# Two layers: scan mixer, ternary FFN, block-masked linear and low-rank FFN

A Trainium2 kernel in raw Bass, and a series of changes to it. Each change is traced through the code, then its result is given.

The kernel runs 1024 tokens as two blocks of four 128-row tiles, and every compute engine walks the step list `order` in program order. The tensor engine accumulates into eight PSUM banks, which `place_psum` hands out in turns: `wait_full` waits for a bank's result, and `wait_bank` waits until the previous tenant is read. Most operands are split into a high half, written by a copy or cast, and a low half, the remainder, and `three_passes` multiplies two such operands. `overlay` gives two groups of SBUF tiles the same base address, so second-layer tiles replace first-layer ones once those are done with, and weights stream through `NSTAGE` slots of `stage`. Semaphores order the engines; the Trainium skill's page "TensorE: Matmul & The Clock Gate" states that matmuls start and complete in program order, so a full signal covers all earlier tensor-engine reads.

## The inputs

The reference program's inputs, by name, type and shape:

~~~text
L0_attn_x: float32 [4, 256, 512]
L0_attn_Win: float32 [64, 512]
L0_attn_bin: float32 [64]
L0_attn_ln1_w: float32 [4, 64]
L0_attn_ln1_b: float32 [4, 64]
L0_attn_phz_re: float32 [4, 64]
L0_attn_phz_im: float32 [4, 64]
L0_attn_lc_re: float32 [4, 64]
L0_attn_lc_im: float32 [4, 64]
L0_attn_sc_lin: float32 [4, 64]
L0_attn_ln2_w: float32 [4, 64]
L0_attn_ln2_b: float32 [4, 64]
L0_attn_W1: float32 [4, 256, 64]
L0_attn_b1: float32 [4, 256]
L0_attn_W2: float32 [4, 64, 256]
L0_attn_b2: float32 [4, 64]
L0_attn_lnl_w: float32 [64]
L0_attn_lnl_b: float32 [64]
L0_attn_Wout: float32 [512, 64]
L0_attn_bout: float32 [512]
L0_ffn_gate_t: int32 [1792, 512]
L0_ffn_up_t: int32 [1792, 512]
L0_ffn_down_t: int32 [512, 1792]
L0_ffn_gate_s: float32 [1792]
L0_ffn_up_s: float32 [1792]
L0_ffn_down_s: float32 [512]
L1_attn_mask: int32 [512, 512]
L1_attn_weight: float32 [512, 512]
L1_attn_bias: float32 [512]
L1_ffn_U1: float32 [512, 128]
L1_ffn_V1: float32 [128, 2752]
L1_ffn_U2: float32 [1376, 128]
L1_ffn_V2: float32 [128, 512]
L1_ffn_b1: float32 [2752]
L1_ffn_b2: float32 [512]
~~~

## The kernel

This version passes the check below. Parts that the changes do not touch are left out, as marked.

~~~python
from contextlib import ExitStack
import concourse.bass as bass
from concourse import mybir
F32 = mybir.dt.float32
F16 = mybir.dt.float16
BF16 = mybir.dt.bfloat16
I32 = mybir.dt.int32
ALU = mybir.AluOpType
ACT = mybir.ActivationFunctionType
AX = mybir.AxisListType
P = 128
NTOK, D = 1024, 512
NBLK = 2
BT = NTOK // NBLK
TPB = BT // P
KT = D // P
SEQ = 256
SPB = BT // SEQ
DEPTH, DIM, DFF = 4, 64, 256
FH = DFF // P
FF = 1792
FT = FF // P
INTER, RANK = 1376, 128
IT = -(-INTER // P)
MB = 32
QUAD = 32
ROWPARTS = 3
HSCALE = DIM
EPS = 1e-5
FIRST_LOADS = 4
NSTAGE = 5
UNITS = 3
FIRST = 2
RING = 6
DPIECES = 4
EARLY = (("ident", P), ("sign", 1), ("gate_s", FT), ("up_s", FT), ("re", DEPTH), ("im", DEPTH),
         ("lc_p", DEPTH), ("lc_q", DEPTH), ("scl", DEPTH), ("ln1_w", DEPTH), ("ln1_b", DEPTH),
         ("ln2_w", DEPTH), ("ln2_b", DEPTH), ("lnl_w", 1), ("lnl_b", 1), ("b1", DEPTH * FH),
         ("fb_gate", IT), ("fb_up", IT))
LATE = (("win", KT * DIM), ("w2", DEPTH * FH * DIM), ("twocentre", DIM), ("blockones", P))
def columns(parts):
    at, n = {}, 0
    for name, width in parts:
        at[name] = n
        n += width
    return at, n
EARLY_AT, N_EARLY = columns(EARLY)
LATE_AT, N_LATE = columns(LATE)
def chunks_of(total):
    return [(c, min(c + D, total)) for c in range(0, total, D)]
V1_CHUNKS = chunks_of(2 * INTER)
U2_CHUNKS = chunks_of(IT * RANK)
def dense_order():
# ... lines 54 to 56 left out
            dense += [("gate", b, f), ("up", b, f)]
        for t in range(TPB):
            dense += [("down", b, t, q) for q in range(DPIECES)]
    dense.insert(U1_AT, ("u1", 0))
    dense += [("hidden", 0, i) for i in range(IT)]
    dense += [("attn", 0, 0), ("hidden_end", 0), ("attn", 0, 1), ("zcopy", 0), ("attn", 0, 2),
              ("out", 0, 0), ("out", 0, 1), ("attn", 0, 3), ("u1", 1), ("out", 0, 2), ("out", 0, 3)]
    hidden = [("hidden", 1, i) for i in range(IT)]
    dense += hidden[:2] + [("attn", 1, 0)] + hidden[2:]
    dense += [("attn", 1, 1), ("hidden_end", 1), ("attn", 1, 2), ("zcopy", 1), ("attn", 1, 3)]
    dense += [("out", 1, t) for t in range(TPB)]
    return dense
def chain(b):
    jobs = [[("win", b), ("ln", b)], [("scale", b)]]
    for l in range(DEPTH):
        jobs += [[("t1", b, l)], [("scan", b, l)], [("zhigh", b, l)], [("zlow", b, l)], [("z", b, l), ("ln", b)],
                 [("scale", b)], [("t3", b, l)], [("low", b, l)], [("w1", b, l)], [("wlow", b, l)],
                 [("w2", b, l), ("ln", b)], [("scale", b)]]
    return jobs + [[("tf", b)], [("low", b, DEPTH)], [("wo", b, 0), ("wo", b, 1)], [("wo", b, 2), ("wo", b, 3)]]
def norm_big(layer, b):
    return ([[("stats", layer, b, t)] for t in range(TPB)] + [[("root", layer, b, 0, TPB)]]
            + [[("norm", layer, b, t)] for t in range(TPB)])
# ... lines 79 to 81 left out
    def place(slots, jobs):
        assert len(slots) == len(jobs)
        for at, job in zip(slots, jobs):
            after[int(at)].append((at, job))
# ... lines 86 to 116 left out
PROLOGUE = (("xt", 0), ("load", 1), ("seed", 0), ("stats", 0), ("root", 0), ("load", 0), ("stats", 1), ("stats", 2),
# ... lines 118 to 122 left out
ACT_NORMS = (3,)
FIRST_DVE = TPB - len(ACT_NORMS)
WORK = {"gate": 4096, "up": 4096, "first": 2048, "down": 1792, "xt": 1024, "yt": 1024, "t1": 1024, "t3": 1024,
        "tf": 1024, "win": 4400, "z": 800, "w1": 2048, "w2": 2600, "wo": 1024, "u1": 6144, "hidden": 4608,
        "hidden_end": 4608, "attn": 6144, "out": 1536}
DRAIN = 2800
EARLY_GROWTHS = 4
WARM = 15
ROOTN = 16
GROWTHS = SEQ.bit_length() - 1
LAG = 3
CODE_LOADS = (("gate", 2, 6), ("up", 2, 6), ("gate", 6, 14), ("up", 6, 14), ("down", 0, 7), ("down", 7, 14))
U1_AT = 85
LOAD_AT = (0, 0, 0, 5.9)
GROW_AT = (0, 0, 0, 1.5, 1.5, 1.5)
LN_AT = (1.9, 2.8, 3.3, 4.2, 6.4, 10.4, 10.8, 12.3, 13)
TABLE_AT = (7.6, 14.9, 24.8, 52.7)
XT_AT = (12.1, 12.4, 13.8, 14.7)
PREP_AT = (0.2, 0.6, 0.8, 0.8)
W1_AT = (15.2, 28.4)
W2_AT = (16.3,)
WOUT_AT = (23.9,)
XBIAS_AT = (18, 43.6)
MASK_AT = (40.7, 45.2, 58, 60.7, 76.7)
# ... lines 147 to 149 left out
CHAIN_AT = ((4.4, 7.4, 9.2, 9.2, 11.1, 11.7, 12.8, 13.6, 15.9, 16.2, 17.4, 18.8, 20, 22.4, 24.9, 24.9, 24.9, 27.2, 29.5, 31.5, 33, 34.5, 35.3, 35.5, 37.2, 40, 41.4, 42.6, 42.9, 42.9, 44.7, 45.9, 47, 47, 49.5, 49.8, 52.1, 53.1, 55.3, 55.3, 57.2, 57.4, 58.8, 60.2, 61.2, 61.2, 64.7, 65.1, 68.3, 68.3, 72.2, 73.7, 74.8, 74.8), (16.3, 18.4, 19.7, 20.6, 20.8, 21.2, 24.8, 26.5, 29.2, 29.3, 31.6, 32.7, 33.4, 34.7, 35.3, 37, 37.5, 38.4, 40, 40.8, 42.8, 42.8, 44.1, 44.1, 46, 48.8, 49.2, 49.7, 50.2, 50.4, 52.1, 53.4, 55.5, 55.7, 58.6, 58.6, 60.4, 62.8, 63, 64.5, 65.6, 65.6, 68.4, 70.6, 72.9, 73.8, 76.6, 76.8, 78, 79.6, 81, 81.6, 84.7, 84.7))
WMASK_AT = (73.4, 87.3, 87.3, 87.9)
W_AT = (83.9, 91.8, 92.2, 94.3)
LN1_AT = ((75.1, 77.7, 77.7, 78.2, 78.7, 80.8, 81.6, 81.6, 81.6, 82.6, 82.6, 82.8, 82.8), (86.7, 95.6, 96.7, 100.9, 101, 101.9, 101.9, 101.9, 103.2, 103.3, 104.8, 104.8, 105.1))
YBIAS_AT = ((102, 108.4, 108.8, 108.8), (111.6, 118.7, 120.2, 123.2))
V2_AT = (96.7,)
def place_psum(order):
# ... lines 157 to 160 left out
    def free_at(key):
        kind, b, *rest = (*key, 0)[:4] if len(key) > 1 else (*key, 0)
        last = {"t1": ("zlow", b, *rest[:1]), "t3": ("low", b, *rest[:1]), "tf": ("low", b, DEPTH),
                "w1": ("wlow", b, *rest[:1]), "attn": ("out", b, *rest[:1]),
                "down": ("down", b, *rest[:1], DPIECES - 1), "hgate": ("hidden", b, *rest[:1]), "xt": ("xl", b, *rest[:1]),
                "hup": ("hidden", b, *rest[:1])}.get(kind, key)
        return begins.get(last, 0) + WORK.get(last[0], 0) + DRAIN
    where, turns, free = {}, [0] * (RING + 2), [0] * RING
    def take(key, bank=None):
        if bank is None:
            bank = min(range(RING), key=lambda i: (free[i], i))
            free[bank] = free_at(key)
        turns[bank] += 1
        where[key] = (bank, turns[bank])
# ... lines 175 to 178 left out
    for step in order:
# ... lines 180 to 191 left out
                take((*step, half))
        elif kind == "hidden":
            take(("hgate", *step[1:]))
            take(("hup", *step[1:]))
        elif kind == "attn":
            take(step, RING + 1 if step[2] == 0 else None)
            if step == ("attn", NBLK - 1, TPB - 1):
                take(("tail",))
        elif kind == "hidden_end":
            take(("zsum", step[1]), RING)
    return where
def two_layers(nc: bass.Bass, x, gate, up, down, mask, weight, v1, u2, u1, v2, params, params2, wide64,
               rows, rows64, out):
    order = build_order()
# ... lines 206 to 212 left out
    with ExitStack() as ctx:
        def sb(name, shape, dt=F32, at=ctx):
            return at.enter_context(nc.sbuf_tensor(name, shape, dt))
        def sem(name):
            return ctx.enter_context(nc.semaphore(name))
        def overlay(first, second):
            size = lambda group: sum(w * (2 if dt == F16 else 4) for _, w, dt in group)
            small, large = sorted((first, second), key=size)
            with ExitStack() as s:
                tiles = {n: s.enter_context(nc.sbuf_tensor(n, [P, w], dt)) for n, w, dt in small}
            tiles |= {n: ctx.enter_context(nc.sbuf_tensor(n, [P, w], dt)) for n, w, dt in large}
            return tiles
        X = sb("X", [P, NTOK // P, D])
        XN = sb("XN", [P, TPB, D])
# ... lines 227 to 230 left out
        ones = sb("ones", [P, P], BF16)
        bc = sb("bc", [P, 2, D])
        rowp = sb("rowp", [P, DEPTH + 1, DIM], BF16)
        centre16 = sb("centre16", [P, DIM], F16)
        r0 = overlay([("xh0", KT * BT, F16), ("xl0", KT * BT, F16), ("winp", 2 * KT * DIM, F16),
                      ("w2p", 2 * DEPTH * FH * DIM, F16)],
                     [("yh0", KT * BT, F16), ("yl0", KT * BT, F16)])
        r5 = overlay([("xh1", KT * BT, F16), ("xl1", KT * BT, F16)], [("U2h", IT * RANK, F16)])
        r6 = overlay([(f"xs{b}", BT, F16) for b in range(NBLK)], [("ph", BT, F16)])
        xs = [r6[f"xs{b}"][:] for b in range(NBLK)]
        r1 = overlay([("gatew", FT * D, F16), ("upw", FT * D, F16)],
                     [("V1h", FT * D, F16), ("V1l", FT * D, F16)])
        r2 = overlay([("hidh", FT * BT, F16), ("hidl", FT * BT, F16)],
                     [("yh1", KT * BT, F16), ("yl1", KT * BT, F16),
                      ("acth", UNITS * BT, F16), ("actl", UNITS * BT, F16)])
        r3 = overlay([("downw", FT * D, F16)],
                     [("V2h", D, F16), ("V2l", D, F16), ("zh", BT, F16), ("zl", BT, F16),
                      ("bias", 2 * D, F32)])
        U2l = sb("U2l", [P, IT * RANK], F16)
        mini = []
        for b in range(NBLK):
            mini += [(f"lno{b}", TPB * P, F32), (f"sh{b}", BT, F16), (f"sl{b}", BT, F16),
                     (f"yffh{b}", FH * BT, F16), (f"yffl{b}", FH * BT, F16)]
        r4 = overlay(mini + [("rot", DEPTH * SEQ, F32), ("rot_t", 2 * SEQ, F32),
                             ("fine", DEPTH * 2 * (ROOTN + 1), F32), ("coarse", DEPTH * 2 * (ROOTN + 1), F32),
                             ("turned", 2 * DEPTH * ROOTN, F32), ("prod", DEPTH * 2 * ROOTN, F32)],
                     [("Wh", KT * D, F16), ("Wl", KT * D, F16)])
        U1h, U1l = sb("U1h", [P, KT * RANK], F16), sb("U1l", [P, KT * RANK], F16)
        silu = sb("silu", [P, UNITS, BT])
        hid = sb("hid", [P, UNITS, BT])
        tmp = sb("tmp", [P, D])
        plow = sb("plow", [P, BT], F16)
        st = sb("st", [P, TPB, 6])
        nmr = sb("nmr", [P, 2, TPB])
        mv = sb("mv", [P, TPB, 2])
        sq = [sb(f"sq{b}", [P, TPB, DIM + 1]) for b in range(NBLK)]
        wsum = sb("wsum", [P, DEPTH * FH])
        var = [sb(f"var{i}", [P, TPB]) for i in range(NBLK + 1)]
# ... lines 269 to 300 left out
        def col(name, i=0, n=1):
            tile, at = (early, EARLY_AT[name]) if name in EARLY_AT else (late, LATE_AT[name])
            return tile[:, at + i:at + i + n]
# ... lines 304 to 306 left out
        DOWN_S, BOUT = range(2)
        bias = tile(r3, "bias", 2)
        banks = [ctx.enter_context(nc.psum_tensor(f"bank{i}", [P, D], F32)) for i in range(RING + 2)]
# ... lines 310 to 339 left out
        centre_ready = sem("centre_ready")
        scan_done = [sem(f"scan_done{b}") for b in range(NBLK)]
        scan_hi = [sem(f"scan_hi{b}") for b in range(NBLK)]
        ff_exact = [sem(f"ff_exact{b}") for b in range(NBLK)]
        p_hi, p_lo, z_hi, z_lo = sem("p_hi"), sem("p_lo"), sem("z_hi"), sem("z_lo")
        out_ready, out_done, last_done, x0_in = sem("out_ready"), sem("out_done"), sem("last_done"), sem("x0_in")
        last_ready = sem("last_ready")
        down_read = sem("down_read")
        wo_added = [sem(f"wo_added{b}") for b in range(NBLK)]
        act_used = sem("act_used")
        low_ready = [sem(f"low_ready{b}") for b in range(NBLK)]
        first_act, offset_ready = sem("first_act"), sem("offset_ready")
        xn_act, nmr_ready, neg_ready = sem("xn_act"), sem("nmr_ready"), sem("neg_ready")
# ... lines 353 to 357 left out
        def wait_full(eng, key):
            bank, turn = psum_at[key]
            eng.wait_ge(full[bank], turn)
        def released(key):
            kind, b, *rest = key if len(key) > 1 else (*key, 0)
            at = b * TPB + (rest[0] if rest else 0) + 1
            return {
                "xt": lambda: (xt_lo, at),
                "yt": lambda: (yt_lo, at),
                "t1": lambda: (z_ready[b], rest[0] + 1),
                "t3": lambda: (low_ready[b], rest[0] + 1),
                "tf": lambda: (low_ready[b], DEPTH + 1),
                "w1": lambda: (ff_ready[b], FH * rest[0] + rest[1] + 1),
                "wo": lambda: (wo_added[b], rest[0] + 1),
                "gate": lambda: (silu_ready, unit(b, rest[0]) + 1),
                "up": lambda: (hid_ready, unit(b, rest[0]) + 1),
                "down": lambda: (down_read, at),
                "maskones": lambda: (mask_on, 1),
                "u1": lambda: (p_lo, b + 1),
                "hgate": lambda: (silu_ready, unit1(b, rest[0]) + 1),
                "hup": lambda: (hid_ready, unit1(b, rest[0]) + 1),
                "zsum": lambda: (z_lo, b + 1),
                "attn": lambda: (out_ready, at),
            }[kind]()
        tenant = {v: k for k, v in psum_at.items()}
        def wait_bank(pe, key):
            bank, turn = psum_at[key]
            if turn > 1:
                pe.wait_ge(*released(tenant[bank, turn - 1]))
        def bank_of(key):
            return banks[psum_at[key][0]]
        def halves(key):
            if key == ("attn", NBLK - 1, TPB - 1):
                return [(key, slice(0, D // 2)), (("tail",), slice(D // 2, D))]
            return [(key, slice(0, D))]
        def full_of(key):
            return full[psum_at[key][0]]
        def landed(eng, cast):
            n = casts.index(cast)
            eng.wait_ge(stage_in[n % NSTAGE], 16 * (n // NSTAGE + 1))
        def wait_codes(eng, *cast):
            for by in codes_ready:
                if cast in ternary[by]:
                    eng.wait_ge(codes_ready[by], ternary[by].index(cast) + 1)
            for i, (kind, first, end) in enumerate(CODE_LOADS):
                if kind == cast[0] and first <= cast[1] < end:
                    eng.wait_ge(codes_in[i], 16)
        def slot(cast):
            return casts.index(cast) % NSTAGE
        def chunk_range(kind, i):
            c0, c1 = {"V1": V1_CHUNKS, "U2": U2_CHUNKS}[kind][i] if kind in ("V1", "U2") else \
                (i * D, (i + 1) * D)
            return c0, c1
        def unit(b, f):
            return b * FT + f
        def unit1(b, i):
            return NBLK * FT + b * IT + i
        rows_of = lambda i: min(P, INTER - i * P)
        ln_count = 2 * DEPTH + 1
        def outer(eng, l, part, work):
            n = [P, ROOTN, ROOTN]
            dst = rot[:, l, :].rearrange("p (a c) -> p a c", a=ROOTN)
            tmp_ = rot_t[:, work, :].rearrange("p (a c) -> p a c", a=ROOTN)
            if part == 2:
                return eng.tensor_tensor(dst, dst, tmp_, ALU.add)
            return eng.tensor_tensor(tmp_ if part else dst, turned[:, part, l, :].unsqueeze(2).to_broadcast(n),
                                     fine[:, l, 0:ROOTN, part].unsqueeze(1).to_broadcast(n), ALU.mult)
        block = ctx.enter_context(nc.Block())
        @block.sync
        def _(sp):
            def load(n):
                kind, i = casts[n]
                if n >= NSTAGE:
                    before = casts[n - NSTAGE]
                    if before[0] in codes:
                        wait_codes(sp, *before)
                    elif before in general:
                        sp.wait_ge(part_lo, general.index(before) + 1)
                    elif before in small:
                        sp.wait_ge(small_lo, small.index(before) + 1)
                    else:
                        sp.wait_ge(masked, before[1] + 1)
                if kind in ("V1", "U2", "W1", "Wout"):
                    c0, c1 = chunk_range(kind, i)
                    at = DEPTH * DFF if kind == "Wout" else 0
                    src = {"V1": v1, "U2": u2}.get(kind, wide64)[:, at + c0:at + c1]
                elif kind in ("U1", "V2"):
                    src, c0, c1 = (u1 if kind == "U1" else v2), 0, D
                else:
                    src, c0, c1 = source[kind][i], 0, D
                dst = stage[:, n % NSTAGE, 0:c1 - c0]
                if kind not in ("gate", "up", "down", "mask"):
                    dst = dst.bitcast(F32)
                sp.dma_start(dst, src).then_inc(stage_in[n % NSTAGE], 16)
            sp.dma_start(X[:, 0, 0:D // 2], x[0][:, 0:D // 2]).then_inc(x_in[0], 16)
            for t in range(1, TPB):
                sp.dma_start(X[:, t, :], x[t]).then_inc(x_in[t], 16)
            for n in range(FIRST_LOADS):
                load(n)
            sp.dma_start(tmp[:, 0:(DEPTH + 1) * DIM], rows64[0].partition_broadcast(P)).then_inc(row64_in, 16)
            sp.dma_start(late[:], params2).then_inc(late_in, 16)
            for t in range(TPB, 2 * TPB):
                sp.dma_start(X[:, t, :], x[t]).then_inc(x_in[t], 16)
            sp.wait_ge(codes_in[0], 16)
            for n in range(FIRST_LOADS, NSTAGE):
                load(n)
            sp.dma_start(bc[:], rows[0:2].partition_broadcast(P)).then_inc(bc_in, 16)
            for n in range(NSTAGE, len(casts)):
                load(n)
            wait_full(sp, ("down", 1, TPB - 1))
            sp.dma_start(bias, rows[2:4].partition_broadcast(P)).then_inc(bias_in, 16)
            for t in range(NTOK // P - 1):
                sp.wait_ge(out_ready, t + 1)
                sp.dma_start(out[t], X[:, t, :]).then_inc(out_done, 16)
            sp.wait_ge(last_ready, 1)
            sp.dma_start(out[NTOK // P - 1][:, 0:D // 2], X[:, NTOK // P - 1, 0:D // 2]).then_inc(out_done, 16)
            sp.wait_ge(out_done, 16 * (NTOK // P))
            sp.wait_ge(last_done, 16)
        @block.tensor
        def _(pe):
            def transpose_tile(key, ready, count):
                wait_bank(pe, key)
                pe.wait_ge(ready, count)
                for k in range(KT):
                    mm = pe.transpose(bank_of(key)[:, k * P:(k + 1) * P],
                                      XN[:, key[2], k * P:(k + 1) * P], ident)
                mm.then_inc(full_of(key), 1)
            def three_passes(dst, lhs, rhs, first, last):
                pe.matmul(dst, lhs[0], rhs[0], start=first, stop=False)
                pe.matmul(dst, lhs[0], rhs[1], start=False, stop=False)
                return pe.matmul(dst, lhs[1], rhs[0], start=False, stop=last)
            def low_rank_down(b, i):
                n = unit1(b, i)
                pe.wait_ge(hid_lo, n + 1)
                if i == 0:
                    if b == 0:
                        pe.wait_ge(part_lo, general.index(("U2", 0)) + 1)
                        pe.wait_ge(ln_ready[0], ln_count)
                    else:
                        pe.wait_ge(z_lo, 1)
                if b == 0 and i * RANK // D > 0:
                    pe.wait_ge(part_lo, general.index(("U2", i * RANK // D)) + 1)
                K, c = rows_of(i), slice(i * RANK, (i + 1) * RANK)
                mm = three_passes(banks[RING][:], [w[0:K, c] for w in split["U2"]],
                                  [a[0:K, n % UNITS, :] for a in (acth, actl)], i == 0, i == IT - 1)
                return mm.then_inc(full[RING] if i == IT - 1 else act_used, 1)
            def add_row(b, i, first):
                n = ROWPARTS * QUAD
                pe.matmul(hrow[b], ones[0:n, :], rowp[0:n, i:i + 1, :].to_broadcast([n, TPB, DIM]),
                          start=first, stop=False, skip_group_check=True)
            def gate_up(key, c, f):
                kind, b = key[0:2]
                for k in range(KT):
                    w = codes[kind][:, f, k * P:(k + 1) * P]
                    pe.matmul(bank_of(key)[:, c], w, xh[b][:, k, c], start=(k == 0), stop=False)
                    mm = pe.matmul(bank_of(key)[:, c], w, xl[b][:, k, c], start=False, stop=(k == KT - 1))
                return mm
            def constants():
                pe.matmul(banks[0][:], ones[:], ones[:, 0:1].to_broadcast([P, D]), start=True, stop=True)
# ... lines 517 to 520 left out
            for step in order:
# ... lines 522 to 548 left out
                elif kind in ("t1", "t3", "tf"):
# ... lines 550 to 554 left out
                    for t in range(TPB):
                        mm = pe.transpose(bank_of(step)[0:n, t * P:(t + 1) * P], lno[b][:, t, 0:n], ident)
                    mm.then_inc(full_of(step), 1)
                elif kind == "z":
                    _, b, l = step
# ... lines 560 to 589 left out
                elif kind == "wo":
# ... lines 591 to 596 left out
                    pe.matmul(bank_of(step)[:], xs[b][:, c], Woutl[:], start=False,
                              stop=True).then_inc(full_of(step), 1)
                elif kind == "first":
                    _, t, f = step
                    pe.wait_ge(xt_lo, t + 1)
                    for kind in ("gate", "up"):
                        wait_codes(pe, kind, f)
                        mm = gate_up((kind, 0, f), slice(t * P, (t + 1) * P), f)
                        if t == TPB - 1:
                            mm.then_inc(full_of((kind, 0, f)), 1)
                elif kind in ("gate", "up") and (step[1] > 0 or step[2] >= FIRST):
                    _, b, f = step
                    wait_bank(pe, step)
                    wait_codes(pe, kind, f)
                    pe.wait_ge(xt_lo, TPB * (b + 1))
                    gate_up(step, slice(0, BT), f).then_inc(full_of(step), 1)
                elif kind == "down":
                    _, b, t, q = step
# ... lines 615 to 618 left out
                    for f in range(edges[q], edges[q + 1]):
                        if t == 0:
                            wait_codes(pe, "down", f)
                            pe.wait_ge(hid_lo, unit(b, f) + 1)
                        for part in (hidh, hidl):
                            mm = pe.matmul(bank_of(key)[:], part[:, f, t * P:(t + 1) * P],
                                           codes["down"][:, f, :], start=(f == 0 and part is hidh),
                                           stop=(f == FT - 1 and part is hidl))
                    if q == DPIECES - 1:
                        mm.then_inc(full_of(key), 1)
                elif kind == "maskones":
                    wait_bank(pe, step)
                    pe.wait_ge(masked, KT)
                    pe.matmul(bank_of(step)[:, 0:KT * D // MB], col("blockones", 0, P), msum[:],
                              start=True, stop=True).then_inc(full_of(step), 1)
                elif kind == "u1":
                    b = step[1]
                    wait_bank(pe, step)
                    pe.wait_ge(yt_lo, TPB * (b + 1))
                    pe.wait_ge(part_lo, general.index(("U1", 0)) + 1)
                    for k in range(KT):
                        c = slice(k * RANK, (k + 1) * RANK)
                        mm = three_passes(bank_of(step)[:], [w[:, c] for w in split["U1"]],
                                          [yh[b][:, k, :], yl[b][:, k, :]], k == 0, k == KT - 1)
                    mm.then_inc(full_of(step), 1)
                elif kind == "hidden":
                    _, b, i = step
                    if i == 0:
                        pe.wait_ge(p_lo, b + 1)
                    if b == 0:
                        pe.wait_ge(part_lo, general.index(("V1", (INTER + i * P + rows_of(i) - 1) // D)) + 1)
                    for key, off in ((("hgate", b, i), 0), (("hup", b, i), INTER)):
                        wait_bank(pe, key)
                        c = slice(off + i * P, off + i * P + rows_of(i))
                        three_passes(bank_of(key)[0:rows_of(i), :], [w[:, c] for w in split["V1"]],
                                     [ph, pl], True, True).then_inc(full_of(key), 1)
                    if i >= LAG:
                        low_rank_down(b, i - LAG)
# ... lines 657 to 660 left out
                elif kind == "attn":
                    _, b, t = step
                    wait_bank(pe, step)
                    if b == 0:
                        pe.wait_ge(part_lo, general.index(("w", KT - 1)) + 1)
                    if (b, t) == (0, 0):
                        pe.wait_ge(ln_ready[1], ln_count)
                    c = slice(t * P, (t + 1) * P)
                    if b * TPB + t == NTOK // P - 1:
                        wait_bank(pe, ("tail",))
                    for key, n in halves(step):
                        for k in range(KT):
                            three_passes(bank_of(key)[:, n], [yh[b][:, k, c], yl[b][:, k, c]],
                                         [Wh[:, k, n], Wl[:, k, n]], k == 0, False)
                elif kind == "out":
                    _, b, t = step
                    pe.wait_ge(z_lo, b + 1)
                    pe.wait_ge(part_lo, general.index(("V2", 0)) + 1)
                    c = slice(t * P, (t + 1) * P)
                    for key, n in halves(("attn", b, t)):
                        three_passes(bank_of(key)[:, n], [zh[:, c], zl[:, c]], [w[:, n] for w in split["V2"]],
                                     False, True).then_inc(full_of(key), 1)
        @block.scalar
        def _(act):
            def hidden_hi(n):
                act.wait_ge(hid_ready, n + 1)
                if n < NBLK * FT:
                    if n == FT:
                        wait_full(act, ("down", 0, TPB - 1))
                    act.activation(hidh[:, n % FT, :], hid[:, n % UNITS, :], ACT.Copy).then_inc(hid_hi, 1)
                else:
                    b, i = divmod(n - NBLK * FT, IT)
                    K = rows_of(i)
                    if i >= UNITS:
                        act.wait_ge(act_used, b * (IT - 1) + i - UNITS + 1)
                    act.activation(acth[0:K, n % UNITS, :], hid[0:K, n % UNITS, :],
                                   ACT.Copy).then_inc(hid_hi, 1)
# ... lines 698 to 703 left out
            for step in order:
# ... lines 705 to 716 left out
                elif kind == "xt":
# ... lines 718 to 720 left out
                    c = slice(t * P, (t + 1) * P)
                    act.activation(xh[b][:, :, c], src, ACT.Copy).then_inc(xt_hi, 1)
                elif kind == "winparts":
                    act.wait_ge(late_in, 16)
# ... lines 725 to 738 left out
                elif kind == "yt":
                    _, b, t = step
                    wait_full(act, step)
                    src = bank_of(step)[:].rearrange("p (k n) -> p k n", k=KT)
                    act.activation(yh[b][:, :, t * P:(t + 1) * P], src, ACT.Copy).then_inc(yt_hi, 1)
                elif kind == "ln":
                    b = step[1]
# ... lines 746 to 776 left out
                elif kind == "gate":
                    _, b, f = step
                    n = unit(b, f)
                    if n >= UNITS:
                        act.wait_ge(hid_ready, n - UNITS + 1)
                    wait_full(act, step)
                    act.activation(silu[:, n % UNITS, :], bank_of(step)[:], ACT.Silu,
# ... lines 784 to 788 left out
                elif kind == "u1":
                    wait_full(act, step)
                    act.activation(ph, bank_of(step)[:], ACT.Copy).then_inc(p_hi, 1)
                elif kind == "hidden":
                    _, b, i = step
                    n = unit1(b, i)
                    K = rows_of(i)
                    act.wait_ge(hid_ready, n - UNITS + 1)
                    wait_full(act, ("hgate", b, i))
                    act.activation(silu[0:K, n % UNITS, :], bank_of(("hgate", b, i))[0:K, :], ACT.Silu,
# ... lines 799 to 801 left out
                elif kind == "hidden_end":
                    hidden_hi(unit1(step[1], IT - 1))
                elif kind == "zcopy":
                    wait_full(act, ("zsum", step[1]))
                    act.activation(zh, banks[RING][:], ACT.Copy).then_inc(z_hi, 1)
            last = NTOK // P - 1
            act.wait_ge(last_ready, 2)
            act.dma_start(out[last][:, D // 2:D], X[:, last, D // 2:D]).then_inc(last_done, 16)
        @block.vector
        def _(dve):
            counts = {}
            def emit(ins, signal=dve_chain, hold=True):
                counts[id(signal)] = counts.get(id(signal), 0) + 1
                ins.then_inc(signal, 1)
                if hold:
                    dve.wait_ge(signal, counts[id(signal)])
            def less_mean(rows, total, signal=dve_chain):
                emit(dve.tensor_reduce(total, rows, AX.X, ALU.add))
                emit(dve.scalar_tensor_tensor(out=rows, in0=rows, scalar=float(HSCALE),
                                              in1=total.unsqueeze(2).to_broadcast(list(rows.shape)),
                                              op0=ALU.mult, op1=ALU.subtract), signal)
            emit(dve.memset(ones[:], 1.0 / QUAD), ones_ready)
            mini_norms = [0] * NBLK
            for step in order:
# ... lines 826 to 844 left out
                elif kind == "norm":
                    _, layer, b, t = step
                    n = b * TPB + t
                    if (layer, b) == (0, 1) or ((layer, b) == (0, 0) and t in ACT_NORMS):
                        continue
                    dve.wait_ge(root_ready[NBLK], t + 1 if (layer, b) == (0, 0) else
                                TPB + layer * NBLK + b)
                    before = layer * NBLK + b - 1
                    if before >= 0:
                        wait_full(dve, ("yt" if before >= NBLK else "xt", before % NBLK, t))
                    emit(dve.tensor_scalar(XN[:, t, :], X[:, n, :], mv[:, t, 0:1], root[NBLK][:, t:t + 1],
                                           ALU.subtract, ALU.mult), xn_ready)
# ... lines 857 to 866 left out
                    emit(dve.tensor_tensor(xl[b][:, :, c], src, xh[b][:, :, c], ALU.subtract), xt_lo)
                elif kind == "yt":
                    _, b, t = step
                    dve.wait_ge(yt_hi, b * TPB + t + 1)
                    c = slice(t * P, (t + 1) * P)
                    src = bank_of(step)[:].rearrange("p (k n) -> p k n", k=KT)
                    emit(dve.tensor_tensor(yl[b][:, :, c], src, yh[b][:, :, c],
                                           ALU.subtract), yt_lo)
                elif kind == "table" and step[1] == 0:
                    dve.wait_ge(tables_ready, 1)
                    for part in range(3):
                        emit(outer(dve, 0, part, 0), hold=part > 0)
                elif kind == "rows":
# ... lines 880 to 926 left out
                elif kind == "low":
                    b = step[1]
                    dve.wait_ge(y_ready[b], 2 * step[2] + 2 if step[2] < DEPTH else 2 * DEPTH + 1)
                    exact = bank_of(("t3", b, step[2]) if step[2] < DEPTH else ("tf", b))[0:DIM, :]
                    emit(dve.tensor_tensor(xs[b][DIM:P, :], exact, xs[b][0:DIM, :], ALU.subtract), low_ready[b])
# ... lines 932 to 965 left out
                elif kind == "cast" and step[1:] not in ternary["act"]:
# ... lines 967 to 974 left out
                        emit(dve.tensor_reduce(msum[:, i * nb:(i + 1) * nb],
                                               src.rearrange("p (a n) -> p a n", n=MB), AX.X, ALU.add),
                             masked)
                    else:
                        src = src.bitcast(F32)
                        if what == "V1":
                            wait_full(dve, ("up", 1, i))
                        if what == "U2":
                            wait_full(dve, ("up", 1, FT - 1))
                        if what == "V2":
                            wait_full(dve, ("down", 1, TPB - 1))
                        if what == "w":
                            dve.wait_ge(w_masked, i + 1)
# ... lines 988 to 993 left out
                elif kind == "up":
                    _, b, f = step
                    n = unit(b, f)
                    if n >= UNITS:
                        dve.wait_ge(hid_lo, n - UNITS + 1)
                    dve.wait_ge(silu_ready, n + 1)
                    wait_full(dve, step)
# ... lines 1001 to 1017 left out
                    wait_full(dve, step)
                    dve.wait_ge(x_biased, TPB * (b + 1))
                    emit(dve.scalar_tensor_tensor(out=X[:, n, :], in0=bank_of(step)[:], scalar=1.0 / HSCALE,
                                                  in1=X[:, n, :], op0=ALU.mult, op1=ALU.add), wo_added[b])
                elif kind == "u1":
                    dve.wait_ge(p_hi, step[1] + 1)
                    emit(dve.tensor_tensor(pl, bank_of(step)[:], ph, ALU.subtract), p_lo)
                elif kind == "hidden":
                    _, b, i = step
                    n = unit1(b, i)
                    K = rows_of(i)
                    key = ("hup", b, i)
                    dve.wait_ge(hid_lo, n - UNITS + 1)
                    dve.wait_ge(silu_ready, n + 1)
                    wait_full(dve, key)
                    emit(dve.scalar_tensor_tensor(out=hid[0:K, n % UNITS, :], in0=bank_of(key)[0:K, :],
                                                  scalar=col("fb_up", i)[0:K, :],
                                                  in1=silu[0:K, n % UNITS, :],
                                                  op0=ALU.add, op1=ALU.mult), hid_ready)
                elif kind == "zcopy":
                    dve.wait_ge(z_hi, step[1] + 1)
                    emit(dve.tensor_tensor(zl, banks[RING][:], zh, ALU.subtract), z_lo)
                elif kind == "out":
                    _, b, t = step
                    n = b * TPB + t
                    dve.wait_ge(y_biased, n + 1)
                    for key, c in halves(("attn", b, t)):
                        wait_full(dve, key)
                        emit(dve.tensor_tensor(X[:, n, c], X[:, n, c], bank_of(key)[:, c], ALU.add),
                             last_ready if n == NTOK // P - 1 else out_ready)
        @block.gpsimd
        def _(pool):
            done = [0]
            def link(ins):
                done[0] += 1
                ins.then_inc(pool_chain, 1)
                pool.wait_ge(pool_chain, done[0])
# ... lines 1055 to 1062 left out
            def inverse_root(i, t=0, n=TPB):
                rooted[i] += 1
                pool.wait_ge(var_ready[i], rooted[i])
                pool.tensor_tensor(root[i][:, t:t + n], var[i][:, t:t + n], powers[:, 0, t:t + n],
                                   ALU.pow).then_inc(root_ready[i], 1)
            for step in order:
# ... lines 1069 to 1133 left out
                elif kind == "xbias":
# ... lines 1135 to 1140 left out
                    for t in range(TPB):
# ... lines 1142 to 1144 left out
                        pool.tensor_tensor(X[:, n, :], X[:, n, :], bc[:, BOUT, :],
                                           ALU.add).then_inc(x_biased, 1)
                elif kind == "ybias":
                    n = step[1] * TPB + step[2]
# ... lines 1149 to 1151 left out
                    pool.wait_ge(xn_ready, FIRST_DVE + n + 1)
                    pool.tensor_tensor(X[:, n, :], X[:, n, :], bias[:, 0, :], ALU.add).then_inc(y_biased, 1)
                elif kind == "up":
                    n = unit(step[1], step[2])
                    pool.wait_ge(hid_hi, n + 1)
                    pool.tensor_tensor(hidl[:, n % FT, :], hid[:, n % UNITS, :], hidh[:, n % FT, :],
                                       ALU.subtract).then_inc(hid_lo, 1)
                elif kind == "hidden":
                    n = unit1(step[1], step[2])
                    K = rows_of(step[2])
                    pool.wait_ge(hid_hi, n + 1)
                    pool.tensor_tensor(actl[0:K, n % UNITS, :], hid[0:K, n % UNITS, :],
                                       acth[0:K, n % UNITS, :], ALU.subtract).then_inc(hid_lo, 1)
                elif kind == "wmask":
                    cast, nb = ("w", step[1]), D // MB
                    landed(pool, cast)
                    pool.wait_ge(mask_on, 1)
                    on = m01[:, cast[1] * nb:(cast[1] + 1) * nb].unsqueeze(2).to_broadcast([P, nb, MB])
                    blocks = stage[:, slot(cast), :].bitcast(F32).rearrange("p (a n) -> p a n", n=MB)
                    pool.tensor_tensor(blocks, blocks, on, ALU.mult).then_inc(w_masked, 1)
                elif kind == "cast" and step[1:] in general:
                    n = general.index(step[1:])
                    c0, c1 = chunk_range(*step[1:])
                    hi, lo = split[step[1]]
                    pool.wait_ge(part_hi, n + 1)
                    pool.tensor_tensor(lo[:, c0:c1], stage[:, slot(step[1:]), 0:c1 - c0].bitcast(F32),
                                       hi[:, c0:c1], ALU.subtract).then_inc(part_lo, 1)
def kernel(**inputs):
    import numpy as np
    import concourse.bacc as bacc
    from concourse.bass_utils import run_bass_kernel_spmd
    a = {k: np.asarray(v) for k, v in inputs.items()}
    A = {k[8:]: v for k, v in a.items() if k.startswith("L0_attn_")}
    tern = {k[7:]: v for k, v in a.items() if k.startswith("L0_ffn_")}
    low = {k[7:]: v for k, v in a.items() if k.startswith("L1_ffn_")}
    def tiles(m, n):
        return np.ascontiguousarray(m.reshape(n, P).T)
    def both(m):
        return np.concatenate([m.T, m.T])
    def inter(m):
        padded = np.zeros(IT * P, m.dtype)
        padded[:INTER] = m
        return tiles(padded, IT)
# ... lines 1195 to 1214 left out
    def codes_in(m):
        return m.reshape(FT, P, KT, P).transpose(0, 3, 2, 1).reshape(FT, P, D)
    arrays = {
# ... lines 1218 to 1228 left out
        "wide64": np.tile(np.concatenate([A["W1"].transpose(2, 0, 1).reshape(DIM, DEPTH * DFF),
# ... lines 1230 to 1235 left out
    for name, value in arrays.items():
        value = np.ascontiguousarray(value)
        feeds[f"in_{name}"] = value
        args.append(nc.dram_tensor(f"in_{name}", value.shape, mybir.dt.from_np(value.dtype),
                                   kind="ExternalInput").ap())
    out = nc.dram_tensor("out_x", (NTOK // P, P, D), F32, kind="ExternalOutput").ap()
# ... lines 1242 to 1245 left out
~~~

## The check

Each version is built for the chip and then run in the instruction-level simulator with its race detector on. The run must end, and the outputs must be finite and agree with the reference within bounds. A version can fail by a data race (a PSUM bank conflict among them), a semaphore race, a deadlock, NaN or inf, wrong values, a read of memory that it has not written, or a refusal by the build. The simulator fills memory that was never written with NaN and refuses most reads of bytes that still belong to an earlier tile.

## Change 1, to the kernel above

~~~diff
--- before.py
+++ after.py
@@ -2,6 +2,7 @@
 import concourse.bass as bass
 from concourse import mybir
 F32 = mybir.dt.float32
+F32R = mybir.dt.float32r
 F16 = mybir.dt.float16
 BF16 = mybir.dt.bfloat16
 I32 = mybir.dt.int32
@@ -195,8 +196,6 @@
             take(("hup", *step[1:]))
         elif kind == "attn":
             take(step, RING + 1 if step[2] == 0 else None)
-            if step == ("attn", NBLK - 1, TPB - 1):
-                take(("tail",))
         elif kind == "hidden_end":
             take(("zsum", step[1]), RING)
     return where
@@ -343,7 +342,6 @@
         ff_exact = [sem(f"ff_exact{b}") for b in range(NBLK)]
         p_hi, p_lo, z_hi, z_lo = sem("p_hi"), sem("p_lo"), sem("z_hi"), sem("z_lo")
         out_ready, out_done, last_done, x0_in = sem("out_ready"), sem("out_done"), sem("last_done"), sem("x0_in")
-        last_ready = sem("last_ready")
         down_read = sem("down_read")
         wo_added = [sem(f"wo_added{b}") for b in range(NBLK)]
         act_used = sem("act_used")
@@ -386,10 +384,6 @@
                 pe.wait_ge(*released(tenant[bank, turn - 1]))
         def bank_of(key):
             return banks[psum_at[key][0]]
-        def halves(key):
-            if key == ("attn", NBLK - 1, TPB - 1):
-                return [(key, slice(0, D // 2)), (("tail",), slice(D // 2, D))]
-            return [(key, slice(0, D))]
         def full_of(key):
             return full[psum_at[key][0]]
         def landed(eng, cast):
@@ -466,11 +460,10 @@
                 load(n)
             wait_full(sp, ("down", 1, TPB - 1))
             sp.dma_start(bias, rows[2:4].partition_broadcast(P)).then_inc(bias_in, 16)
-            for t in range(NTOK // P - 1):
+            for t in range(NTOK // P):
                 sp.wait_ge(out_ready, t + 1)
-                sp.dma_start(out[t], X[:, t, :]).then_inc(out_done, 16)
-            sp.wait_ge(last_ready, 1)
-            sp.dma_start(out[NTOK // P - 1][:, 0:D // 2], X[:, NTOK // P - 1, 0:D // 2]).then_inc(out_done, 16)
+                c = slice(0, D // 2) if t == NTOK // P - 1 else slice(0, D)
+                sp.dma_start(out[t][:, c], X[:, t, c]).then_inc(out_done, 16)
             sp.wait_ge(out_done, 16 * (NTOK // P))
             sp.wait_ge(last_done, 16)
         @block.tensor
@@ -666,20 +659,17 @@
                     if (b, t) == (0, 0):
                         pe.wait_ge(ln_ready[1], ln_count)
                     c = slice(t * P, (t + 1) * P)
-                    if b * TPB + t == NTOK // P - 1:
-                        wait_bank(pe, ("tail",))
-                    for key, n in halves(step):
-                        for k in range(KT):
-                            three_passes(bank_of(key)[:, n], [yh[b][:, k, c], yl[b][:, k, c]],
-                                         [Wh[:, k, n], Wl[:, k, n]], k == 0, False)
+                    for k in range(KT):
+                        three_passes(bank_of(step)[:], [yh[b][:, k, c], yl[b][:, k, c]],
+                                     [Wh[:, k, :], Wl[:, k, :]], k == 0, False)
                 elif kind == "out":
                     _, b, t = step
                     pe.wait_ge(z_lo, b + 1)
                     pe.wait_ge(part_lo, general.index(("V2", 0)) + 1)
                     c = slice(t * P, (t + 1) * P)
-                    for key, n in halves(("attn", b, t)):
-                        three_passes(bank_of(key)[:, n], [zh[:, c], zl[:, c]], [w[:, n] for w in split["V2"]],
-                                     False, True).then_inc(full_of(key), 1)
+                    key = ("attn", b, t)
+                    three_passes(bank_of(key)[:], [zh[:, c], zl[:, c]], split["V2"],
+                                 False, True).then_inc(full_of(key), 1)
         @block.scalar
         def _(act):
             def hidden_hi(n):
@@ -805,7 +795,7 @@
                     wait_full(act, ("zsum", step[1]))
                     act.activation(zh, banks[RING][:], ACT.Copy).then_inc(z_hi, 1)
             last = NTOK // P - 1
-            act.wait_ge(last_ready, 2)
+            act.wait_ge(out_ready, last + 1)
             act.dma_start(out[last][:, D // 2:D], X[:, last, D // 2:D]).then_inc(last_done, 16)
         @block.vector
         def _(dve):
@@ -1041,10 +1031,9 @@
                     _, b, t = step
                     n = b * TPB + t
                     dve.wait_ge(y_biased, n + 1)
-                    for key, c in halves(("attn", b, t)):
-                        wait_full(dve, key)
-                        emit(dve.tensor_tensor(X[:, n, c], X[:, n, c], bank_of(key)[:, c], ALU.add),
-                             last_ready if n == NTOK // P - 1 else out_ready)
+                    wait_full(dve, ("attn", b, t))
+                    emit(dve.tensor_tensor(X[:, n, :], X[:, n, :], bank_of(("attn", b, t))[:],
+                                           ALU.add), out_ready)
         @block.gpsimd
         def _(pool):
             done = [0]
~~~

The change drops the ("tail",) bank, last_ready and halves, so the last token tile is accumulated in one bank, added by one vector instruction signalled on out_ready, and stored in two halves by two queues. Two things are to be checked: whether out_ready reaches last + 1 only after all of the last tile of X is written, and whether every bank's turns stay matched to its waits without ("tail",).

`emit` attaches one increment to each vector instruction, and each `("out", b, t)` step now issues one `dve.tensor_tensor(X[:, n, :], ...)` on `out_ready`. Tiles 0 to 7 give counts 1 to 8, and `hold` makes the vector queue wait for each count before it goes on. The eighth increment therefore belongs to the instruction that writes all 512 columns of tile 7. SP's last trip waits for `t + 1` = 8 and stores columns 0 to 255; the scalar queue waits for `last + 1` = 8 and stores 256 to 511. SP's eight stores add 128 to `out_done`, as its wait asks, and `last_done` gets its 16.

The key `("tail",)` had one `take`, one `wait_bank` and one full signal from the second half. All three go together. `("attn", 1, 3)` keeps one `take`, one `wait_bank` and one `then_inc(full_of(key), 1)`, met by one `wait_full`. Its 512 fp32 columns fill one `[P, D]` bank; `k == 0` starts the group and the `out` passes stop it. Turns and signals stay equal.

Verdict: it passes the check.

Result: the version passed the check.

## Change 2, on top of change 1

~~~diff
--- before.py
+++ after.py
@@ -233,19 +233,19 @@
         centre16 = sb("centre16", [P, DIM], F16)
         r0 = overlay([("xh0", KT * BT, F16), ("xl0", KT * BT, F16), ("winp", 2 * KT * DIM, F16),
                       ("w2p", 2 * DEPTH * FH * DIM, F16)],
-                     [("yh0", KT * BT, F16), ("yl0", KT * BT, F16)])
-        r5 = overlay([("xh1", KT * BT, F16), ("xl1", KT * BT, F16)], [("U2h", IT * RANK, F16)])
-        r6 = overlay([(f"xs{b}", BT, F16) for b in range(NBLK)], [("ph", BT, F16)])
+                     [("yh0", KT * BT, F32R), ("yl0", KT * BT, F32R)])
+        r5 = overlay([("xh1", KT * BT, F16), ("xl1", KT * BT, F16)], [("U2h", IT * RANK, F32R)])
+        r6 = overlay([(f"xs{b}", BT, F16) for b in range(NBLK)], [("ph", BT, F32R)])
         xs = [r6[f"xs{b}"][:] for b in range(NBLK)]
         r1 = overlay([("gatew", FT * D, F16), ("upw", FT * D, F16)],
-                     [("V1h", FT * D, F16), ("V1l", FT * D, F16)])
+                     [("V1h", FT * D // 2, F32R), ("V1l", FT * D // 2, F32R)])
         r2 = overlay([("hidh", FT * BT, F16), ("hidl", FT * BT, F16)],
-                     [("yh1", KT * BT, F16), ("yl1", KT * BT, F16),
-                      ("acth", UNITS * BT, F16), ("actl", UNITS * BT, F16)])
+                     [("yh1", KT * BT, F32R), ("yl1", KT * BT, F32R),
+                      ("acth", UNITS * BT, F32R), ("actl", UNITS * BT, F32R)])
         r3 = overlay([("downw", FT * D, F16)],
-                     [("V2h", D, F16), ("V2l", D, F16), ("zh", BT, F16), ("zl", BT, F16),
+                     [("V2h", D, F32R), ("V2l", D, F32R), ("zh", BT, F32R), ("zl", BT, F32R),
                       ("bias", 2 * D, F32)])
-        U2l = sb("U2l", [P, IT * RANK], F16)
+        U2l = sb("U2l", [P, IT * RANK], F32R)
         mini = []
         for b in range(NBLK):
             mini += [(f"lno{b}", TPB * P, F32), (f"sh{b}", BT, F16), (f"sl{b}", BT, F16),
@@ -253,12 +253,12 @@
         r4 = overlay(mini + [("rot", DEPTH * SEQ, F32), ("rot_t", 2 * SEQ, F32),
                              ("fine", DEPTH * 2 * (ROOTN + 1), F32), ("coarse", DEPTH * 2 * (ROOTN + 1), F32),
                              ("turned", 2 * DEPTH * ROOTN, F32), ("prod", DEPTH * 2 * ROOTN, F32)],
-                     [("Wh", KT * D, F16), ("Wl", KT * D, F16)])
-        U1h, U1l = sb("U1h", [P, KT * RANK], F16), sb("U1l", [P, KT * RANK], F16)
+                     [("Wh", KT * D, F32R), ("Wl", KT * D, F32R)])
+        U1h, U1l = sb("U1h", [P, KT * RANK], F32R), sb("U1l", [P, KT * RANK], F32R)
         silu = sb("silu", [P, UNITS, BT])
         hid = sb("hid", [P, UNITS, BT])
         tmp = sb("tmp", [P, D])
-        plow = sb("plow", [P, BT], F16)
+        plow = sb("plow", [P, BT], F32R)
         st = sb("st", [P, TPB, 6])
         nmr = sb("nmr", [P, 2, TPB])
         mv = sb("mv", [P, TPB, 2])
@@ -860,7 +860,7 @@
                     dve.wait_ge(yt_hi, b * TPB + t + 1)
                     c = slice(t * P, (t + 1) * P)
                     src = bank_of(step)[:].rearrange("p (k n) -> p k n", k=KT)
-                    emit(dve.tensor_tensor(yl[b][:, :, c], src, yh[b][:, :, c],
+                    emit(dve.tensor_tensor(yl[b][:, :, c], src, yh[b][:, :, c].bitcast(F32),
                                            ALU.subtract), yt_lo)
                 elif kind == "table" and step[1] == 0:
                     dve.wait_ge(tables_ready, 1)
@@ -968,7 +968,7 @@
                     else:
                         src = src.bitcast(F32)
                         if what == "V1":
-                            wait_full(dve, ("up", 1, i))
+                            wait_full(dve, ("up", 1, 2 * i + 1))
                         if what == "U2":
                             wait_full(dve, ("up", 1, FT - 1))
                         if what == "V2":
@@ -1011,7 +1011,7 @@
                                                   in1=X[:, n, :], op0=ALU.mult, op1=ALU.add), wo_added[b])
                 elif kind == "u1":
                     dve.wait_ge(p_hi, step[1] + 1)
-                    emit(dve.tensor_tensor(pl, bank_of(step)[:], ph, ALU.subtract), p_lo)
+                    emit(dve.tensor_tensor(pl, bank_of(step)[:], ph.bitcast(F32), ALU.subtract), p_lo)
                 elif kind == "hidden":
                     _, b, i = step
                     n = unit1(b, i)
@@ -1150,7 +1150,7 @@
                     K = rows_of(step[2])
                     pool.wait_ge(hid_hi, n + 1)
                     pool.tensor_tensor(actl[0:K, n % UNITS, :], hid[0:K, n % UNITS, :],
-                                       acth[0:K, n % UNITS, :], ALU.subtract).then_inc(hid_lo, 1)
+                                       acth[0:K, n % UNITS, :].bitcast(F32), ALU.subtract).then_inc(hid_lo, 1)
                 elif kind == "wmask":
                     cast, nb = ("w", step[1]), D // MB
                     landed(pool, cast)
@@ -1164,7 +1164,7 @@
                     hi, lo = split[step[1]]
                     pool.wait_ge(part_hi, n + 1)
                     pool.tensor_tensor(lo[:, c0:c1], stage[:, slot(step[1:]), 0:c1 - c0].bitcast(F32),
-                                       hi[:, c0:c1], ALU.subtract).then_inc(part_lo, 1)
+                                       hi[:, c0:c1].bitcast(F32), ALU.subtract).then_inc(part_lo, 1)
 def kernel(**inputs):
     import numpy as np
     import concourse.bacc as bacc
~~~

The change retypes the second layer's split operands from F16 to F32R, resizes V1h and V1l, adds bitcasts to F32, and moves the V1 wait to ("up", 1, 2 * i + 1). Two things are to be checked: whether every tensor_tensor that subtracts a high half, into yl, pl, zl, actl or lo, reads it under an accepted dtype, and whether each widened overlay tile is written only after its earlier tenants' last reads.

The subtractions into `yl`, `pl`, `actl` and `lo` read their high halves through `.bitcast(F32)`; `zh` goes in as F32R. Both types have 4 bytes, so shapes agree, and the Trainium skill's page on VectorE has it compute in FP32. Each low half is the exact value less the stored high half.

Chunk i of V1 is now 2048 bytes, over codes 2i and 2i + 1 of `gatew` (V1h) and `upw` (V1l). The wait on `("up", 1, 2 * i + 1)` follows both. `U2h` reaches into `xl1` and waits for `("up", 1, FT - 1)`.

`ph` reaches over `xs1`, last read by `("wo", 1, 3)` at slot 84.7, before `U1_AT = 85`. `yl0` covers `winp` and `w2p`: `("w2", 1, 3)` has slot 78, and the root that block 0's `yt` needs has 78.7. `Wl` now covers block 1's `lno1` to `yffl1`, finished by `("tf", 1)` at 81, whose bank the vector `low` reads at 81.6; `W_AT` starts at 83.9. `yh1` and `yl1` follow block 1's `yt` transposes, whose norm needs the results of that block's `down` steps; `acth`, `actl`, `zh` and `zl` follow `hidden` matmuls, issued after every `down`.

Verdict: it passes the check.

Result: the version passed the check.

## Change 3, on top of change 1

~~~diff
--- before.py
+++ after.py
@@ -2,7 +2,6 @@
 import concourse.bass as bass
 from concourse import mybir
 F32 = mybir.dt.float32
-F32R = mybir.dt.float32r
 F16 = mybir.dt.float16
 BF16 = mybir.dt.bfloat16
 I32 = mybir.dt.int32
@@ -238,7 +237,7 @@
         r6 = overlay([(f"xs{b}", BT, F16) for b in range(NBLK)], [("ph", BT, F16)])
         xs = [r6[f"xs{b}"][:] for b in range(NBLK)]
         r1 = overlay([("gatew", FT * D, F16), ("upw", FT * D, F16)],
-                     [("V1h", FT * D, F16), ("V1l", FT * D, F16)])
+                     [("V1h", FT * D // 2, F16), ("V1l", FT * D // 2, F16)])
         r2 = overlay([("hidh", FT * BT, F16), ("hidl", FT * BT, F16)],
                      [("yh1", KT * BT, F16), ("yl1", KT * BT, F16),
                       ("acth", UNITS * BT, F16), ("actl", UNITS * BT, F16)])
~~~

The change removes the constant F32R and halves the columns of V1h and V1l, which stay F16 and stay overlaid on gatew and upw in r1. Two things are to be checked: whether the wait on ("up", 1, i) covers the last read of all codes lying under chunk i of both V1h and V1l, and whether FT * D // 2 columns hold all 2 * INTER columns of V1.

V1h and V1l now have 14 × 512 / 2 = 3584 F16 columns, 7168 bytes each, against 14336 bytes each for `gatew` and `upw`. `overlay` allocates the smaller group, releases it, and allocates the larger one from the same base. V1h therefore takes bytes 0 to 7167 and V1l bytes 7168 to 14335, both inside `gatew`; nothing lies over `upw`. A code is 512 F16 values, 1024 bytes, so chunk i of V1h covers gate code i, but chunk i of V1l covers gate code 7 + i.

The cast of chunk 0 waits for `("up", 1, 0)`, which closes the reads of codes 0 only. The pool engine then writes V1l columns 0 to 511 over gate code 7. Block 1 issues gate and up per f, so `("gate", 1, 7)` comes 13 dense steps after `("up", 1, 0)`, and its `codes[kind][:, f, k * P:(k + 1) * P]` reads `gatew` bytes that V1l has taken.

The column count holds: 2 * INTER = 2752 fits in 3584. The `gatew` read fails, and a chip could multiply by V1 remainders there.

Verdict: it reads memory that it has not written, or goes out of bounds.

Result: the version read memory that it had not written, or went out of bounds.

~~~text
RuntimeError: Attempt to read data for sbuf tensor gatew (id: 33) accessed memory that's potentially conflicting with
  - V1l (line 220, 
~~~

## Change 4, on top of change 2

~~~diff
--- before.py
+++ after.py
@@ -968,7 +968,7 @@
                     else:
                         src = src.bitcast(F32)
                         if what == "V1":
-                            wait_full(dve, ("up", 1, 2 * i + 1))
+                            wait_full(dve, ("up", 1, i))
                         if what == "U2":
                             wait_full(dve, ("up", 1, FT - 1))
                         if what == "V2":
@@ -1026,7 +1026,7 @@
                                                   op0=ALU.add, op1=ALU.mult), hid_ready)
                 elif kind == "zcopy":
                     dve.wait_ge(z_hi, step[1] + 1)
-                    emit(dve.tensor_tensor(zl, banks[RING][:], zh, ALU.subtract), z_lo)
+                    emit(dve.tensor_tensor(zl, banks[RING][:], zh.bitcast(F32), ALU.subtract), z_lo)
                 elif kind == "out":
                     _, b, t = step
                     n = b * TPB + t
~~~

The change makes the V1 cast wait for ("up", 1, i) in place of ("up", 1, 2 * i + 1), and makes zcopy read zh through a bitcast to F32. Two things are to be checked: whether the full signal of ("up", 1, i) follows the last read of every gatew and upw code under chunk i of V1h and V1l, and whether zh.bitcast(F32) gives the subtraction into zl the values written before z_hi.

V1h and V1l have 3584 F32R columns, 14336 bytes each, so V1h lies exactly over `gatew` and V1l exactly over `upw`. A chunk of 512 columns is 2048 bytes and a code is 1024, so chunk 0 of V1l covers `upw` codes 0 and 1. For i = 0 the wait now names `("up", 1, 0)`. Its full signal comes from the last matmul on code 0. Block 1 then issues `("gate", 1, 1)` and `("up", 1, 1)`, and the latter reads `upw` code 1 against `xh[1]` and `xl[1]`. A full count from an earlier matmul carries nothing about these.

The vector cast may pass that wait, and `pool.wait_ge(part_hi, n + 1)` then lets the pool engine write columns 0 to 511 of V1l while `("up", 1, 1)` is still reading code 1. That is a race on `upw`. V1h over `gatew` code 1 lacks cover from this wait too, but `("gate", 1, 1)` runs earlier on the tensor queue, so the `upw` read lies further past the awaited signal.

`zh.bitcast(F32)` is sound: same 4-byte elements, read after `z_hi`.

Verdict: it fails with a data race.

Result: the version failed with a data race.

~~~text
RaceCondition: Single-core race (core 0)
WRITE(V1l) without proper synchronization with prior op READ(upw) which is PE instruction #800, but this WRITE is only synchronized with PE instructions through #798.
Prior Instruction I-1144 :  PE Matmult out=[dt.float32@bank4_set:[[512, 128], [1, 512]]] in=[dt.float16@xl1_set:[[2048, 128], [1, 512]], dt.float16@upw_set+512:[[7168, 128], [1, 128]]] start_tensor_calc=False stop_tensor_calc=False tile_size=(128, 128) tile_position=(0, 0) 
Current Instruction I-3990 :  PL TensorTensor wait:S[part_hi]>=2 out=[dt.float32r@V1l_set:[[3584, 128], [1, 512]]] in=[dt.float32@stage_set:[[2560, 128], [1, 512]], dt.float32@V1h_set:[[3584, 128], [1, 512]]] op=AluOpType.subtract  update:S[part_lo]++1
~~~
